# A change to a kernel

A Trainium2 kernel in Tile for eight cores. Each change is traced through the code before it is run; then its result is given, and at the end why.

## The inputs

From the reference program:

~~~python
kernel_name = 'mk_decoder_postln_d1_seqx_r4_52bafe'
~~~

The reference program's inputs, by name, type and shape, before any split over the cores:

~~~text
x: bfloat16 [2, 1024, 256]
ctx_1024: bfloat16 [2, 64, 256]
L0_attn_W_in: bfloat16 [256, 64]
L0_attn_b_in: bfloat16 [64]
L0_attn_W_gate: bfloat16 [256, 256]
L0_attn_b_gate: bfloat16 [256]
L0_attn_W_out: bfloat16 [256, 256]
L0_attn_b_out: bfloat16 [256]
L0_attn_A: bfloat16 [64, 64]
L0_attn_Bm: bfloat16 [64, 64]
L0_attn_C: bfloat16 [256, 64]
L0_attn_D: bfloat16 [256, 64]
L0_xattn_Wq: bfloat16 [256, 256]
L0_xattn_bq: bfloat16 [256]
L0_xattn_Wk: bfloat16 [256, 256]
L0_xattn_bk: bfloat16 [256]
L0_xattn_Wv: bfloat16 [256, 256]
L0_xattn_bv: bfloat16 [256]
L0_xattn_Wo: bfloat16 [256, 256]
L0_xattn_bo: bfloat16 [256]
L0_ffn_Wr: bfloat16 [256, 8]
L0_ffn_br: bfloat16 [8]
L0_ffn_W_up: bfloat16 [4, 256, 682]
L0_ffn_b_up: bfloat16 [4, 682]
L0_ffn_W_down: bfloat16 [8, 682, 256]
L0_ffn_b_down: bfloat16 [8, 256]
~~~

## The kernel

This version passes the check below.

~~~python
import numpy as np
import ml_dtypes
import concourse.bass as bass
from concourse import mybir
from concourse.replica_groups import get_cc_xor_peer_info
A = mybir.AluOpType
ACTF = mybir.ActivationFunctionType
AX = mybir.AxisListType
ET = mybir.EngineType
dt = mybir.dt
F32 = dt.float32
BF = dt.bfloat16
GROUPS = [list(range(8))]
EPS = 1e-5
F = 682
CAP = 256.0
ROUNDS = 6
def input_shard_spec():
    return {
        "x": ("core_a", ("core_b", "hbm"), None),
        "ctx_1024": ("core_a", None, None),
    }
def _tables():
    ident = np.eye(128, dtype=np.float32)
    ones = np.ones((128, 128), np.float32)
    mask = np.zeros((128, 8), np.float32)
    for p in range(128):
        mask[p, p // 16] = 0.25
    selc = np.zeros((128, 16), np.float32)
    for p in range(128):
        selc[p, p % 16] = 1.0
    small = np.concatenate([ident, ones, mask, selc], 1)
    sel = np.zeros((16, 1024), np.float32)
    for b in range(8):
        for m in range(128):
            sel[2 * b + m // 64, b * 128 + m] = -1.0
    pm = np.zeros((8, 64, 24), np.float32)
    for c in range(8):
        for d in range(3):
            j = c - 1 - d
            if j >= 0 and j // 4 == c // 4:
                pm[c, :, d * 8 + j] = 1.0
    f = np.zeros((ROUNDS, 16))
    df = np.zeros((ROUNDS, 16))
    i = np.arange(16)
    f[0] = 2.0 ** (-64 + 4 * (i + 1))
    f[1] = 2.0 ** (4 * (i + 1) / 17.0)
    w = 2.0 ** (4 / 17.0) - 1
    for r in range(2, ROUNDS):
        f[r] = 1 + w * (i + 1) / 17.0
        w = w / 17.0 * (1 + 2.0 ** -16)
    for r in range(ROUNDS):
        df[r] = f[r] - np.concatenate([[2.0 ** -64 if r == 0 else 1.0], f[r][:-1]])
    add = np.concatenate([np.tile((f[2:] - 1).T, (8, 1)), np.tile(df[2:].reshape(1, -1), (128, 1))], 1)
    tf = np.concatenate([np.tile(f.T, (8, 1)), np.tile(df.reshape(1, -1), (128, 1)), add], 1)
    bf = ml_dtypes.bfloat16
    return small.astype(bf), sel.astype(bf), pm.astype(bf), tf.astype(np.float32)
def kernel(tc, ins, outs):
    nc = tc.nc
    out = outs[0]
    small_np, sel_np, pm_np, f32_np = _tables()
    small_d = nc.inline_tensor(small_np, name="tab_small")
    sel_d = nc.inline_tensor(sel_np, name="tab_sel")
    pm_d = nc.inline_tensor(pm_np, name="tab_pm")
    f32_d = nc.inline_tensor(f32_np, name="tab_f32")
    V, S, G, T = nc.vector, nc.scalar, nc.gpsimd, nc.tensor
    NTF = f32_np.shape[1]
    with tc.sbuf_pool(name="sbuf", bufs=1) as sb, tc.psum_pool(name="ps", bufs=7) as pp, tc.psum_pool(name="pd", bufs=1) as pd:
        def t_(shape, dtype, name):
            return sb.tile(shape, dtype, name=name)
        def ps(shape, dtype=F32):
            return pp.tile(shape, dtype, name="bank", tag="bank")
        def mm(o, lhsT, rhs, start, stop):
            T.matmul(o, lhsT=lhsT, rhs=rhs, start=start, stop=stop, skip_group_check=True)
        def flat(ap):
            return ap.rearrange("p a b -> p (a b)")
        x_sb = t_([128, 2, 256], BF, "x_sb")
        tab = t_([128, 280], BF, "tab")
        win = t_([128, 2, 64], BF, "win")
        ch1 = t_([64, 128], BF, "ch1")
        bm = t_([128, 64], BF, "bm")
        cd = t_([128, 2, 128], BF, "cd")
        wg = t_([128, 2, 256], BF, "wg")
        wo1 = t_([128, 2, 256], BF, "wo1")
        ctx = t_([64, 256], BF, "ctx")
        wq = t_([128, 2, 256], BF, "wq")
        wk = t_([128, 2, 256], BF, "wk")
        wv = t_([128, 2, 256], BF, "wv")
        wo2 = t_([128, 2, 256], BF, "wo2")
        wr = t_([128, 2, 8], BF, "wr")
        wup = t_([128, 4, 2, F], BF, "wup")
        wdn = t_([128, 4, 5, 2, 256], BF, "wdn")
        wdl = t_([128, 8, 256], BF, "wdl")
        wupl = t_([128, 2, 2, 128], BF, "wupl")
        brow = t_([26, 128], BF, "brow")
        bul = t_([2, 128], BF, "bul")
        brw = t_([128, 5, 256], BF, "brw")
        pm = t_([64, 3, 8], BF, "pm")
        zz = t_([128, 512], BF, "zz")
        V.memset(zz[:], 0.0)
        V.memset(brw[:, 3], 0.0)
        sel = t_([128, 1024], BF, "sel")
        G.memset(sel[:], 0.0)
        tf = t_([128, NTF], F32, "tf")
        def kt(a):
            return a[:, :].rearrange("(k p) f -> p k f", p=128)
        def row(a):
            return a[:].unsqueeze(0)
        ld = nc.sync.dma_start
        ld(out=ch1[:, 0:64], in_=ins["L0_attn_A"][:, :])
        ld(out=tab[:], in_=small_d[:, :])
        ld(out=x_sb[:], in_=ins["x"][0].rearrange("(t p) h -> p t h", p=128))
        ld(out=bm[64:128, :], in_=ins["L0_attn_Bm"][:, :])
        ld(out=win[:], in_=kt(ins["L0_attn_W_in"]))
        ld(out=brw[0:1, 3, 0:64], in_=row(ins["L0_attn_b_in"]))
        ld(out=cd[:, :, 0:64], in_=kt(ins["L0_attn_C"]))
        ld(out=cd[:, :, 64:128], in_=kt(ins["L0_attn_D"]))
        ld(out=wg[:], in_=kt(ins["L0_attn_W_gate"]))
        pid = nc.sync.partition_id()
        ld(out=pm[:], in_=pm_d[bass.ds(pid, 1), :, :].rearrange("o p f -> (o p) f"))
        ld(out=ctx[:], in_=ins["ctx_1024"][0])
        ld(out=wk[:], in_=kt(ins["L0_xattn_Wk"]))
        ld(out=wv[:], in_=kt(ins["L0_xattn_Wv"]))
        ld(out=wo1[:], in_=kt(ins["L0_attn_W_out"]))
        V.memset(bul[:], 0.0)
        for h in (42, 106):
            V.memset(bul[:, h:h + 1], 1.28125)
        V.memset(brw[:, 0:3], 0.0)
        V.memset(brw[:, 4], 0.0)
        orow = t_([128, 128], BF, "orow")
        V.memset(orow[:], 1.0)
        gd = nc.gpsimd.dma_start
        gd(out=brow[0:2, :], in_=ins["L0_attn_b_gate"][:].rearrange("(k p) -> k p", p=128))
        gd(out=brow[2:4, :], in_=ins["L0_xattn_bq"][:].rearrange("(k p) -> k p", p=128))
        gd(out=brow[4:6, :], in_=ins["L0_xattn_bk"][:].rearrange("(k p) -> k p", p=128))
        gd(out=brow[6:26, :], in_=ins["L0_ffn_b_up"][:, 0:640].rearrange("g (k p) -> g k p", p=128))
        for h in range(2):
            gd(out=bul[:, 64 * h:64 * h + 42], in_=ins["L0_ffn_b_up"][:, 640:F].rearrange("(q h) f -> h q f", h=2)[h])
        for h in range(2):
            gd(out=brw[64 * h:64 * h + 1, 0, :], in_=row(ins["L0_attn_b_out"]))
        gd(out=brw[0:1, 1, :], in_=row(ins["L0_xattn_bv"]))
        gd(out=brw[0:1, 2, :], in_=row(ins["L0_xattn_bo"]))
        ld(out=wq[:], in_=kt(ins["L0_xattn_Wq"]))
        ld(out=sel[0:16], in_=sel_d[:, :])
        ld(out=wo2[:], in_=kt(ins["L0_xattn_Wo"]))
        ld(out=brw[0:1, 4, 0:8], in_=row(ins["L0_ffn_br"]))
        ld(out=wr[:], in_=kt(ins["L0_ffn_Wr"]))
        ld(out=tf[:], in_=f32_d[:, :])
        ident = tab[:, 0:128]
        ones = tab[:, 128:256]
        hmask = tab[:, 256:264]
        selc = tab[:, 264:280]
        i64 = tab[0:64, 0:64]
        i64h = tab[64:128, 64:128]
        e_send = t_([64, 16], BF, "e_send")
        e_recv = t_([64, 8, 16], BF, "e_recv")
        p_send = t_([128, 256], F32, "p_send")
        p_recv = t_([128, 256], F32, "p_recv")
        th_send = t_([128, 8], F32, "th_send")
        th_recv = t_([128, 8, 8], F32, "th_recv")
        o_send = t_([128, 2, 256], BF, "o_send")
        o_recv = [t_([128, 8, 256], BF, f"o_recv{i}") for i in range(2)]
        neghalf = t_([128, 1], F32, "neghalf")
        V.memset(neghalf[:], -0.5)
        epst = t_([128, 1], F32, "epst")
        V.memset(epst[:], EPS)
        vbd = t_([128, 8, 34], BF, "vbd")
        V.memset(e_send[:], 0.0)
        V.memset(vbd[:], 0.0)
        V.memset(vbd[0:64, :, 16:17], 1.0)
        V.memset(vbd[64:128, :, 33:34], 1.0)
        mid = [t_([128, 5, 256], BF, f"mid{g}") for g in range(4)]
        midl = [t_([128, 256], BF, f"midl{g}") for g in range(2)]
        V.memset(th_send[:], 0.0)
        mxt = [t_([128, 128], BF, f"mx{t}") for t in range(2)]
        for t in range(2):
            G.memset(mxt[t][:], 0.0)
        with tc.collective(replica_groups=GROUPS,
                           shared_outs=[e_recv[:], p_recv[:], th_recv[:], o_recv[0][:], o_recv[1][:]], sems=5) as cc:
            s_e, s_p, s_t, s_o0, s_o1 = cc.sems
            s_o = [s_o0, s_o1]
            def aux():
                return pd.tile([128, 512], F32, name="dm", tag="dm")
            dm_ps = aux()
            def warm(n):
                mm(dm_ps[:, 0:n], zz[:, 0:128], zz[:, 0:n], True, True)
            man = tc.manual_schedule(engines={ET.PE, ET.Activation, ET.DVE, ET.Pool, ET.SP})
            man.__enter__()
            identf = t_([128, 128], F32, "identf")
            pw = t_([64, 4, 64], BF, "pw")
            tri = t_([64, 2, 64], BF, "tri")
            tru = {4: tri[:, 0], 16: tri[:, 1], 64: pw[:, 3]}
            aa = {1: ch1[:, 0:64], 64: pw[:, 1], 128: pw[:, 2]}
            att = {1: ch1[:, 64:128]}
            for n in (2, 4, 8, 16, 32, 256):
                aa[n] = t_([64, 64], BF, f"a{n}")[:]
            for n in (2, 4, 8, 16, 32, 64, 128, 256, 512):
                att[n] = t_([64, 64], BF, f"at{n}")[:]
            def chain(n):
                p0 = ps([64, 64])
                mm(p0[:], att[n], aa[n], True, True)
                V.tensor_copy(aa[2 * n], p0[:])
                p1 = ps([64, 64])
                mm(p1[:], aa[n], att[n], True, True)
                S.activation(att[2 * n], p1[:], ACTF.Copy)
            def triple(n):
                p_ = ps([64, 64])
                mm(p_[:], att[n], aa[2 * n], True, True)
                V.tensor_copy(tru[n], p_[:])
            G.tensor_copy(pw[:, 0], i64)
            G.tensor_copy(identf[:], ident)
            G.memset(wupl[:], 0.0)
            dumb = t_([128, 1], F32, "dumb")
            S.activation(dumb[:], neghalf[:], ACTF.Tanh)
            ta_ps = ps([64, 64], BF)
            T.transpose(ta_ps[:], aa[1], i64)
            V.tensor_copy(att[1], ta_ps[:])
            xT = t_([128, 2, 256], BF, "xT")
            def x_t(k):
                xt_ps = ps([128, 256], BF)
                for t in range(2):
                    T.transpose(xt_ps[:, t * 128:(t + 1) * 128], x_sb[:, t, k * 128:(k + 1) * 128], ident)
                if k == 0:
                    V.tensor_copy(xT[:, k], xt_ps[:])
                else:
                    S.activation(xT[:, k], xt_ps[:], ACTF.Copy)
            tb_ps = ps([64, 64], BF)
            T.transpose(tb_ps[:], bm[64:128, :], i64h)
            gt = t_([64, 5, 64], BF, "gt")
            S.activation(gt[:, 0], tb_ps[:], ACTF.Copy)
            chain(1)
            x_t(0)
            x_t(1)
            ba = t_([128, 4, 64], BF, "ba")
            b0_ps = ps([128, 64])
            mm(b0_ps[64:128], gt[:, 0], aa[1], True, True)
            S.activation(ba[64:128, 1], b0_ps[64:128], ACTF.Copy)
            b1_ps = ps([64, 64])
            mm(b1_ps[:], aa[1], gt[:, 0], True, True)
            V.tensor_copy(gt[:, 1], b1_ps[:])
            ut = t_([128, 256], BF, "ut")
            u_ps = [ps([128, 128]), ps([128, 128])]
            for h in range(2):
                hs = slice(h * 128, (h + 1) * 128)
                mm(u_ps[h][64:128, :], win[:, 0], xT[:, 0, hs], True, False)
                mm(u_ps[h][64:128, :], win[:, 1], xT[:, 1, hs], False, False)
                mm(u_ps[h][64:128, :], brw[:, 3, 0:64], ones, False, True)
            chain(2)
            V.tensor_copy(ut[64:128, 0:128], u_ps[0][64:128, :])
            S.activation(ut[64:128, 128:256], u_ps[1][64:128, :], ACTF.Copy)
            b2_ps = ps([128, 2, 64])
            mm(b2_ps[64:128, 0], gt[:, 0], aa[2], True, False)
            mm(b2_ps[64:128, 1], gt[:, 1], aa[2], False, True)
            V.tensor_copy(ba[64:128, 2:4], b2_ps[64:128])
            u4a = ut[:].rearrange("p (c i) -> p c i", i=4)
            u4 = u4a[64:128]
            def blocks(p_, src, ws, dst):
                for i in (3, 2, 1, 0):
                    mm(p_[:], ws[i], src[:, :, i], i == 3, i == 0)
                V.tensor_copy(dst, p_[:])
            cdT = t_([128, 256], BF, "cdT")
            cd_ps = ps([128, 256], BF)
            for d in range(2):
                T.transpose(cd_ps[:, d * 128:(d + 1) * 128], cd[:, d], ident)
            chain(4)
            S.activation(cdT[:], cd_ps[:], ACTF.Copy, scale=0.5)
            e1 = t_([64, 64], BF, "e1")
            blocks(ps([64, 64]), u4, [ba[64:128, 3], ba[64:128, 2], ba[64:128, 1], bm[64:128, :]], e1[:])
            e1v = e1[:].rearrange("p (c i) -> p c i", i=4)
            chain(8)
            triple(4)
            g_ps = ps([64, 3, 64])
            mm(g_ps[:, 0], aa[2], gt[:, 0], True, False)
            mm(g_ps[:, 1], aa[2], gt[:, 1], False, False)
            mm(g_ps[:, 2], aa[1], att[2], False, True)
            bcol = t_([128, 28], F32, "bcol")
            b_ps = ps([128, 32], BF)
            T.transpose(b_ps[:, 0:26], brow[:], ident[0:26, 0:26])
            T.transpose(b_ps[:, 26:28], bul[:], ident[0:2, 0:2])
            V.tensor_copy(bcol[:], b_ps[:, 0:28])
            bg2 = t_([128, 2], F32, "bg2")
            V.tensor_scalar(bg2[:], bcol[:, 0:2], 0.5, None, A.mult)
            chain(16)
            e2 = t_([64, 16], BF, "e2")
            blocks(ps([64, 16]), e1v, [tru[4], aa[8], aa[4], i64], e2[:])
            e2v = e2[:].rearrange("p (c i) -> p c i", i=4)
            triple(16)
            chain(32)
            V.tensor_copy(gt[:, 2:5], g_ps[:])
            h_ps = ps([128, 128])
            h3_ps, h2_ps = h_ps[0:64, 0:4], h_ps[0:64, 16:32]
            h1_ps = [h_ps[0:64, 64:128], h_ps[64:128, 64:128]]
            def local(p_, ev, w1, w2, start):
                pv = p_.rearrange("p (b j) -> p b j", j=4)
                mm(pv[:, :, 1:4], i64, ev[:, :, 0:3], start, False)
                mm(pv[:, :, 2:4], w1, ev[:, :, 0:2], False, False)
                mm(pv[:, :, 3:4], w2, ev[:, :, 0:1], False, False)
            for h in range(2):
                local(h1_ps[h], e1v, aa[4], aa[8], True)
            blocks(ps([64, 4]), e2v, [tru[16], aa[32], aa[16], i64], e_send[:, 0:4])
            cc.remote_dma_broadcast_einops(e_recv[:], e_send[:], remote_sem=s_e, repeat="R p f -> S p R f")
            local(h2_ps, e2v, aa[16], aa[32], False)
            dl_ps = ps([64, 128], BF)
            T.transpose(dl_ps[:], cd[:, 1, 64:128], ident)
            dT = t_([64, 128], BF, "dT")
            V.tensor_scalar(dT[:], dl_ps[:], 0.5, None, A.mult)
            bc = t_([128, 4, 256], BF, "bc")
            DS = [slice(0, 128), slice(128, 256)]
            LO, HI = slice(0, 64), slice(64, 128)
            bcp = {}
            def bcs(k):
                bcp[k] = p_ = ps([128, 256])
                for d, (a, b) in enumerate(((LO, HI), (HI, LO))):
                    mm(p_[a, DS[d]], [att[1], att[2], gt[:, 4], att[4]][k], cdT[0:64, DS[d]], d == 0, d == 1)
                    mm(p_[b, DS[d]], gt[:, k], cdT[0:64, DS[d]], d == 0, d == 1)
            def bce(k):
                p_ = bcp[k]
                if k % 2:
                    S.activation(bc[:, k], p_[:], ACTF.Copy)
                elif k:
                    V.tensor_copy(bc[:, k], p_[:])
                else:
                    S.activation(bc[LO, k, DS[0]], p_[LO, DS[0]], ACTF.Copy)
                    S.activation(bc[HI, k, DS[1]], p_[HI, DS[1]], ACTF.Copy)
                    V.tensor_tensor(bc[HI, k, DS[0]], p_[HI, DS[0]], cdT[HI, DS[0]], A.add)
                    V.tensor_tensor(bc[LO, k, DS[1]], p_[LO, DS[1]], dT[:], A.add)
            chain(64)
            bcs(0)
            bce(0)
            ul_ps = ps([64, 256])
            mm(ul_ps[:], i64h, ut[64:128, :], True, True)
            S.activation(ut[0:64, :], ul_ps[:], ACTF.Copy)
            e3 = e_send
            mm(h3_ps[:, 1:4], i64, e3[:, 0:3], False, False)
            mm(h3_ps[:, 2:4], aa[64], e3[:, 0:2], False, False)
            mm(h3_ps[:, 3:4], aa[128], e3[:, 0:1], False, False)
            chain(128)
            triple(64)
            bcs(1)
            bcs(2)
            p5 = ps([64, 64])
            mm(p5[:], aa[256], att[256], True, True)
            S.activation(att[512], p5[:], ACTF.Copy)
            w3 = [t_([64, 4, 64], BF, f"w3_{d}") for d in range(2)]
            kbd = t_([128, 2, 8, 64], BF, "kbd")
            kT = t_([128, 2, 64], BF, "kT")
            kp = []
            def ctx_k():
                for d in range(2):
                    k_ps = ps([128, 64])
                    for k in range(2):
                        mm(k_ps[:], wk[:, k, d * 128:(d + 1) * 128], ctxT[:, k, 0], k == 0, k == 1)
                    kp.append(k_ps)
            def mk_kbd(d):
                    G.tensor_tensor(kbd[:, d], kT[:, d].unsqueeze(1).to_broadcast([128, 8, 64]),
                                    hmask.unsqueeze(2).to_broadcast([128, 8, 64]), A.mult)
            def wcarry(d, n):
                p_ = ps([64, 256])
                mm(p_[:], att[n], flat(pw[:]), True, True)
                if d == 0:
                    V.tensor_copy(flat(w3[d][:]), p_[:])
                else:
                    S.activation(flat(w3[d][:]), p_[:], ACTF.Copy)
            bce(2)
            cc.wait_inc(s_e, 16, acquire=[e_recv[:]])
            c_ps = ps([64, 8])
            for i, w in ((3, i64), (2, aa[64]), (1, aa[128]), (0, tru[64])):
                mm(c_ps[:], w, e_recv[:, :, i], i == 3, i == 0)
            sm = t_([64, 3, 8], F32, "sm")
            V.tensor_tensor(sm[:], c_ps[:].unsqueeze(1).to_broadcast([64, 3, 8]), pm[:], A.mult)
            s3 = t_([64, 3], BF, "s3")
            with nc.allow_low_precision("one non-zero term"):
                V.tensor_reduce(s3[:], sm[:], AX.X, A.add)
            wcarry(0, 256)
            wcarry(1, 512)
            bce(1)
            bcs(3)
            bce(3)
            y_ps = [ps([128, 256]) for d in range(2)]
            yv = [y_ps[d][:].rearrange("p (c i) -> p c i", i=4) for d in range(2)]
            def y_local(ks):
                for k in ks:
                    for d, r in enumerate((HI, LO)):
                        if k == 0:
                            mm(y_ps[d][:], bc[r, 0, DS[d]], ut[r, :], True, False)
                        else:
                            mm(yv[d][:, :, k:4], bc[r, k, DS[d]], u4a[r, :, 0:4 - k], False, False)
            tg = t_([128, 2, 256], BF, "tg")
            gp = {}
            def gate_mm(d, ks=range(2)):
                if 0 in ks:
                    gp[d] = ps([128, 256])
                for k in ks:
                    mm(gp[d][:], wg[:, k, d * 128:(d + 1) * 128], xT[:, k], k == 0, k == 1)
            def gate_act(d):
                S.activation(tg[:, d], gp[d][:], ACTF.Tanh, bias=bg2[:, d:d + 1], scale=0.5)
            def ctx_v():
                vv_ps = ps([128, 256])
                for k in range(2):
                    mm(vv_ps[:], ctxT[:, k].rearrange("p a b -> p (a b)"), wv[:, k], k == 0, False)
                mm(vv_ps[:], ones, brw[:, 1], False, True)
                vv3 = vv_ps[:].rearrange("p (b c) -> p b c", c=32)
                def evac():
                    S.activation(vbd[0:64, :, 0:16], vv3[0:64, :, 0:16], ACTF.Copy)
                    S.activation(vbd[64:128, :, 17:33], vv3[64:128, :, 16:32], ACTF.Copy)
                return evac
            scrap = t_([64, 128], BF, "scrap")
            ld(out=scrap[:], in_=e_recv[:].rearrange("p a b -> p (a b)"))
            for g in range(4):
                ld(out=wup[:, g], in_=ins["L0_ffn_W_up"][g].rearrange("(k p) f -> p k f", p=128))
                for e in range(2):
                    ld(out=wdn[:, g, :, e, :],
                       in_=ins["L0_ffn_W_down"][2 * g + e, 0:640, :].rearrange("(t p) h -> p t h", p=128))
                if g == 0:
                    for q in range(4):
                        h = 64 * (q % 2)
                        ld(out=wdl[h:h + 42, 2 * q:2 * q + 2],
                           in_=ins["L0_ffn_W_down"][2 * q:2 * q + 2, 640:F, :].rearrange("e p h -> p e h"))
                    for h in range(2):
                        ld(out=wdl[64 * h + 42:64 * h + 43].rearrange("p (a g j) c -> p g a (j c)", g=2, j=2)[:, h],
                           in_=ins["L0_ffn_b_down"][:, :].rearrange("(a g j) c -> g a (j c)", g=2, j=2)[h].unsqueeze(0))
            cx_ps = ps([128, 2, 64], BF)
            for k in range(2):
                T.transpose(cx_ps[:, k], ctx[:, k * 128:(k + 1) * 128], i64)
            ctxT = t_([128, 2, 2, 64], BF, "ctxT")
            S.activation(ctxT[:], cx_ps[:].unsqueeze(2).to_broadcast([128, 2, 2, 64]), ACTF.Copy)
            for d in range(3):
                for b in range(4):
                    w = pw[:, b] if d == 0 else w3[d - 1][:, b]
                    mm(h3_ps[:, b:b + 1], w, s3[:, d:d + 1], False, d == 2 and b == 3)
            h3 = t_([64, 4], BF, "h3")
            V.tensor_copy(h3[:], h3_ps)
            y_local((0, 1))
            h2v = h2_ps.rearrange("p (b j) -> p b j", j=4)
            for j, w in enumerate((i64, aa[16], aa[32], tru[16])):
                mm(h2v[:, :, j], w, h3[:], False, j == 3)
            h2 = t_([64, 16], BF, "h2")
            V.tensor_copy(h2[:], h2_ps)
            y_local((2, 3))
            ctx_k()
            for j, w in enumerate((i64, aa[4], aa[8], tru[4])):
                for h in range(2):
                    mm(h1_ps[h].rearrange("p (b j) -> p b j", j=4)[:, :, j], w, h2[:], False, j == 3)
            h1 = t_([128, 64], BF, "h1")
            V.tensor_copy(h1[:], h_ps[:, 64:128])
            gate_mm(0)
            gate_act(0)
            for i in range(4):
                for d, r in enumerate((LO, HI)):
                    mm(yv[d][:, :, i], bc[r, i, DS[d]], h1[r], False, i == 3)
            gate_mm(1)
            gate_act(1)
            S.preload_act_table_set("natural_log_exp_and_others")
            def ln_stats(src):
                st = sb.tile([128, 6], F32, name="st", bufs=6)
                mv = sb.tile([128, 2], F32, name="mv", bufs=6)
                V.bn_stats(st[:], src)
                V.bn_aggr(mv[:], st[:])
                return mv
            def ln_rstd(mv):
                lv = sb.tile([128, 1], F32, name="lv", bufs=6)
                rs = sb.tile([128, 1], F32, name="rs", bufs=6)
                S.activation(lv[:], mv[:, 1:2], ACTF.Ln, bias=epst[:])
                S.activation(rs[:], lv[:], ACTF.Exp, scale=-0.5)
                return rs
            def ln_nm(mv, rs):
                nm = sb.tile([128, 1], F32, name="nm", bufs=4)
                G.tensor_scalar(nm[:], mv[:, 0:1], rs[:], -1.0, A.mult, A.mult)
                return nm
            def ln_apply(src, dst, mv, rs, on_act):
                if not on_act:
                    V.tensor_scalar(dst, src, mv[:, 0:1], rs[:], A.subtract, A.mult)
                else:
                    nm = ln_nm(mv, rs)
                    S.activation(dst, src, ACTF.Identity, bias=nm[:], scale=rs[:])
            def transpose_tok(src, dst, eng, dtype=BF, dst32=None):
                p_ = ps([128, 2, 128], dtype)
                for k in range(2):
                    T.transpose(p_[:, k], src[:, k * 128:(k + 1) * 128], ident if dtype == BF else identf[:])
                if dst32 is not None:
                    S.activation(dst32, p_[:], ACTF.Copy)
                if eng is V:
                    V.tensor_copy(dst, p_[:])
                else:
                    S.activation(dst, p_[:], ACTF.Copy)
            yg = t_([128, 2, 256], BF, "yg")
            x1 = t_([128, 2, 256], F32, "x1")
            x1T = t_([128, 2, 256], BF, "x1T")
            x2 = t_([128, 2, 256], F32, "x2")
            x2Tf = t_([128, 2, 256], F32, "x2Tf")
            wrf = t_([128, 2, 8], F32, "wrf")
            G.tensor_copy(wrf[:], wr[:])
            x2T = t_([128, 2, 256], BF, "x2T")
            qT = t_([128, 2, 256], BF, "qT")
            TS = [slice(0, 128), slice(128, 256)]
            TT = range(2)
            for d in range(2):
                V.scalar_tensor_tensor(yg[:, d], tg[:, d], 1.0, y_ps[d][:], A.add, A.mult)
            for d in range(2):
                V.tensor_scalar(kT[:, d], kp[d][:], bcol[:, 4 + d:5 + d], None, A.add)
                mk_kbd(d)
            r_ps = []
            for t in TT:
                r_ps.append(ps([128, 256]))
                mm(r_ps[t][:], ident, x_sb[:, t], True, False)
            for t, r in enumerate((LO, HI)):
                mm(r_ps[t][:], orow[r, :], brw[r, 0], False, False)
            for d in range(2):
                for t in TT:
                    mm(r_ps[t][:], yg[:, d, TS[t]], wo1[:, d], False, d == 1)
            v_evac = ctx_v()
            mv = [ln_stats(r_ps[t][:]) for t in TT]
            rs = [ln_rstd(mv[t]) for t in TT]
            for _ in range(2):
                warm(384)
            x1b = t_([128, 2, 256], BF, "x1b")
            x1lo = t_([128, 2, 256], BF, "x1lo")
            nms = [ln_nm(mv[t], rs[t]) for t in TT]
            for t in TT:
                ln_apply(r_ps[t][:], x1b[:, t], mv[t], rs[t], False)
            for t in TT:
                S.activation(x1[:, t], r_ps[t][:], ACTF.Identity, bias=nms[t][:], scale=rs[t][:])
            for t in TT:
                G.tensor_tensor(x1lo[:, t], x1[:, t], x1b[:, t], A.subtract)
            for t in TT:
                G.memset(o_recv[t][:].bitcast(F32), 0.0)
            transpose_tok(x1b[:, 0], x1T[:, :, TS[0]], V)
            warm(128)
            def qproj(t):
                for d in range(2):
                    q_ps = ps([128, 128])
                    for k in range(2):
                        mm(q_ps[:], wq[:, k, d * 128:(d + 1) * 128], x1T[:, k, TS[t]], k == 0, k == 1)
                    S.activation(qT[:, d, TS[t]], q_ps[:], ACTF.Identity, bias=bcol[:, 2 + d:3 + d])
            mx = mxt
            mT = [t_([128, 128], BF, f"mT{t}") for t in TT]
            pT = [t_([128, 8, 128], BF, f"pT{t}") for t in TT]
            def scores(t, d):
                s_ps = ps([128, 8, 64])
                mm(flat(s_ps[:]), qT[:, d, TS[t]], flat(kbd[:, d]), True, True)
                V.tensor_reduce(mx[t][:, d * 8:(d + 1) * 8], s_ps[:], AX.X, A.max)
            sp = {}
            def st_main(t, d):
                sp[t, d] = ps([128, 4, 128])
                for b in range(4):
                    mm(sp[t, d][:, b], flat(kbd[:, d, 2 * b:2 * b + 2]), qT[:, d, TS[t]], b == 0, False)
            def st_max(t, d):
                for b in range(4):
                    mm(sp[t, d][:, b], sel[:, (d * 4 + b) * 128:(d * 4 + b + 1) * 128], mT[t][:], False, b == 3)
                S.activation(pT[t][:, d * 4:(d + 1) * 4], sp[t, d][:], ACTF.Exp)
            def mx_t(t, eng):
                m_ps = ps([128, 128], BF)
                T.transpose(m_ps[:], mx[t][:], ident)
                if eng is V:
                    V.tensor_copy(mT[t][:], m_ps[:])
                else:
                    S.activation(mT[t][:], m_ps[:], ACTF.Copy)
            rc = [t_([128, 16], F32, f"rc{t}") for t in TT]
            on = [t_([128, 256], BF, f"on{t}") for t in TT]
            oT = [t_([128, 2, 128], BF, f"oT{t}") for t in TT]
            def pv(t):
                o_ps = ps([128, 16, 17])
                for b in range(8):
                    mm(flat(o_ps[:, 2 * b:2 * b + 2]), pT[t][:, b], vbd[:, b], b == 0, b == 7)
                V.reciprocal(rc[t][:], o_ps[:, :, 16])
                V.tensor_tensor(on[t][:].rearrange("p (a b) -> p a b", b=16), o_ps[:, :, 0:16],
                                rc[t][:].unsqueeze(2).to_broadcast([128, 16, 16]), A.mult)
            transpose_tok(x1b[:, 1], x1T[:, :, TS[1]], V)
            qproj(0)
            scores(0, 0)
            scores(0, 1)
            qproj(1)
            v_evac()
            scores(1, 0)
            scores(1, 1)
            mx_t(0, S)
            st_main(0, 0)
            st_main(0, 1)
            st_max(0, 0)
            st_max(0, 1)
            mx_t(1, V)
            st_main(1, 0)
            st_main(1, 1)
            st_max(1, 0)
            st_max(1, 1)
            pv(0)
            r2 = [None, None]
            def resid(t):
                r2[t] = ps([128, 256])
                mm(r2[t][:], ident, x1b[:, t], True, False)
                mm(r2[t][:], ident, x1lo[:, t], False, False)
                mm(r2[t][:], ones, brw[:, 2], False, False)
            resid(0)
            pv(1)
            transpose_tok(on[0][:], oT[0][:], S)
            resid(1)
            for d in range(2):
                mm(r2[0][:], oT[0][:, d], wo2[:, d], False, d == 1)
            transpose_tok(on[1][:], oT[1][:], V)
            for d in range(2):
                mm(r2[1][:], oT[1][:, d], wo2[:, d], False, d == 1)
            mv = [ln_stats(r2[t][:]) for t in TT]
            rs = [ln_rstd(mv[t]) for t in TT]
            for _ in range(4):
                warm(512)
            x2b = t_([128, 2, 256], BF, "x2b")
            for t in TT:
                ln_apply(r2[t][:], x2b[:, t], mv[t], rs[t], False)
            for t in TT:
                ln_apply(r2[t][:], x2[:, t], mv[t], rs[t], True)
            for t in TT:
                transpose_tok(x2b[:, t], x2T[:, :, TS[t]], V)
                warm(512)
            for t in TT:
                transpose_tok(x2[:, t], x2Tf[:, :, TS[t]], S, F32)
            lm = t_([128, 2], F32, "lm")
            le = t_([128, 2, 8], F32, "le")
            lsum = t_([128, 2], F32, "lsum")
            lr = t_([128, 2], F32, "lr")
            P16 = t_([128, 2, 128], F32, "P16")
            P = P16[:].rearrange("p t (e a) -> p t e a", a=16)[:, :, :, 0]
            l_ps = aux()[:, 0:16].rearrange("p (t e) -> p t e", t=2)
            def router():
                for t in TT:
                    mm(l_ps[:, t], ones, brw[:, 4, 0:8], t == 0, False)
                    for k in range(2):
                        mm(l_ps[:, t], x2Tf[:, k, TS[t]], wrf[:, k], False, k == 1)
                V.tensor_reduce(lm[:], l_ps, AX.X, A.max, negate=True)
                for t in TT:
                    S.activation(le[:, t], l_ps[:, t], ACTF.Exp, bias=lm[:, t:t + 1], accum_out=lsum[:, t:t + 1])
                V.reciprocal(lr[:], lsum[:])
                for t in TT:
                    V.tensor_scalar(P16[:, t].rearrange("p (e a) -> p e a", a=16),
                                    le[:, t].unsqueeze(2).to_broadcast([128, 8, 16]), lr[:, t:t + 1], None, A.mult)
            if True:
                ffo = t_([128, 2, 4, 256], BF, "ffo")
                acc = [t_([128, 256], F32, f"acc{t}") for t in TT]
                gtw = t_([128, 2, 8], F32, "gtw")
                B = [ps([128, 2, 256]) for _ in range(7)]
                pend = []
                def flush():
                    for o, i, b in pend:
                        S.activation(o, i, ACTF.Silu, bias=b)
                    pend.clear()
                def up(g, f, b, h=0, hold_=False):
                    for k in range(2):
                        mm(B[b][:, h], wup[:, g, k, f * 128:f * 128 + 128], x2T[:, k], h == 0 and k == 0, k == 1)
                    pend.append((mid[g][:, f], B[b][:, h], bcol[:, 6 + g * 5 + f:7 + g * 5 + f]))
                    if not hold_:
                        flush()
                def upl(q, b, h=0, hold_=False):
                    for k in range(2):
                        mm(B[b][:, h], wupl[:, q, k], x2T[:, k], h == 0 and k == 0, k == 1)
                    pend.append((midl[q][0:107], B[b][0:107, h], bcol[0:107, 26 + q:27 + q]))
                    if not hold_:
                        flush()
                for g in range(4):
                    G.tensor_copy(wupl[:, g // 2, :, 64 * (g % 2):64 * (g % 2) + 42], wup[:, g, :, 640:F])
                hold = {(0, 0): B[6], (0, 1): B[0], (1, 0): B[2], (1, 1): B[3], (2, 0): B[6], (3, 0): B[0], (2, 1): B[1]}
                half = [B[4][:, 0], B[5][:, 0]]
                def keep(g, t):
                    S.activation(flat(ffo[:, t, 2 * g:2 * g + 2]), flat(hold[g, t][:]), ACTF.Copy)
                def down(g, t, f):
                    mm(flat(hold[g, t][:]), mid[g][:, f, TS[t]], flat(wdn[:, g, f]), g % 2 == 0 and f == 0, g % 2 == 1 and f == 4)
                    if g == 1 and f == 4:
                        keep(g, t)
                def last(g, t):
                    m = midl[g // 2]
                    mm(flat(hold[g, t][:]), m[0:43, TS[t]], flat(wdl[0:43, 2 * g:2 * g + 2]), False, True)
                    m, w = m[64:107, TS[t]], wdl[64:107, 2 * g + 2:2 * g + 4]
                    if (g, t) == (2, 1):
                        for e in range(2):
                            mm(half[e], m, w[:, e], True, False)
                    else:
                        mm(flat(hold[g + 1, t][:]), m, flat(w), True, False)
                    if g == 0:
                        keep(g, t)
                def down1(e):
                    for f in range(5):
                        mm(half[e], mid[3][:, f, TS[1]], wdn[:, 3, f, e], False, f == 4)
                def combine(t, es):
                    for e in es:
                        src = (ffo[:, t, e] if e < 4 else hold[2, t][:, e - 4] if e < 6
                               else hold[3, 0][:, e - 6] if t == 0 else half[e - 6])
                        prev = x2[:, t] if e == 0 else acc[t][:]
                        V.scalar_tensor_tensor(acc[t][:], src, gtw[:, t, e:e + 1], prev, A.mult, A.add)
                gated = t_([128, 4, 256], F32, "gated")
                def side(es):
                    for e in es:
                        S.activation(gated[:, e], ffo[:, 1, e], ACTF.Identity, scale=gtw[:, 1, e:e + 1])
                        G.tensor_tensor(acc[1][:], gated[:, e], x2[:, 1] if e == 0 else acc[1][:], A.add)
                def gather(t):
                    for arm in tc.SwitchCoreId([ET.Pool], n=128):
                        r = arm.logical % 8
                        base = arm.logical - r
                        if r:
                            to = get_cc_xor_peer_info(arm.logical, r, node_id_4=arm.node_id_4)
                            cc.remote_dma(o_recv[t][:, r], o_send[:, t], remote_sem=s_o[t], pid=to.peer_pid,
                                          routing_id=to.peer_routing_id, dma_engine_mask=to.peer_dma_mask)
                        else:
                            n = sum(bin(get_cc_xor_peer_info(base + q, q, node_id_4=arm.node_id_4).peer_dma_mask).count("1")
                                    for q in range(1, 8))
                            cc.wait_inc(s_o[t], n, acquire=[o_recv[t][:]])
                def send_p():
                    pt_ps = aux()[:, 0:256]
                    for t in TT:
                        T.transpose(pt_ps[:, TS[t]], P16[:, t], identf[:])
                    V.tensor_copy(p_send[:], pt_ps)
                    cc.remote_dma_broadcast_einops(p_recv[:], p_send[:], remote_sem=s_p, rearrange="R (S a) f -> S (R a) f")
                    cc.wait_inc(s_p, 16, acquire=[p_recv[:]])
                    count(tf[:, 0:1])
                scr = t_([128, 256], BF, "scr")
                st8 = {}
                NA = ROUNDS - 2
                grid = t_([128, NA + 16 * NA], F32, "grid")
                def count(thr, dlt=None):
                    cnt = sb.tile([128, 1], BF, name="cnt", bufs=2)
                    with nc.allow_low_precision("counts to 256 are exact"):
                        if dlt is None:
                            V.tensor_scalar(scr[:], p_recv[:], thr, 0.0, A.is_ge, A.add, accum_out=cnt[:])
                        else:
                            V.scalar_tensor_tensor(scr[:], p_recv[:], dlt, thr.to_broadcast([128, 256]), A.subtract, A.is_ge,
                                                   accum_out=cnt[:])
                    st8["cnt"] = cnt
                def search(r):
                    c_ = aux()[:, 0:16]
                    mm(c_, st8["cnt"][:].to_broadcast([128, 128]), selc, True, True)
                    dlt = sb.tile([128, 1], F32, name="dlt", bufs=2)
                    junk = sb.tile([128, 16], F32, name="junk", bufs=2)
                    k = ROUNDS + 16 * r
                    inc = tf[:, k:k + 16] if r < 2 else grid[:, NA + 16 * (r - 2):NA + 16 * (r - 1)]
                    V.scalar_tensor_tensor(junk[:], c_, CAP, inc, A.is_ge, A.mult, accum_out=dlt[:])
                    lo = sb.tile([128, 1], F32, name="lo", bufs=3)
                    base = 2.0 ** -64 if r == 0 else 1.0
                    if r == ROUNDS - 1:
                        V.tensor_tensor(th_send[:, 0:1], dlt[:], st8["lo"][:], A.add)
                        cc.remote_dma_broadcast_einops(th_recv[:], th_send[:], remote_sem=s_t, repeat="R p f -> S p R f")
                        return
                    nxt = sb.tile([128, 1], F32, name="nxt", bufs=2)
                    if r < 2:
                        thr = sb.tile([128, 1], F32, name="thr", bufs=2)
                        V.tensor_scalar(thr[:], dlt[:], base, tf[:, 1:2] if r == 0 else st8["nxt"][:], A.add, A.mult)
                        count(thr[:])
                    else:
                        count(st8["nxt"][:], dlt[:])
                    if r == 0:
                        V.tensor_scalar(lo[:], dlt[:], base, None, A.add)
                        V.tensor_tensor(nxt[:], lo[:], tf[:, 2:3], A.mult)
                    elif r == 1:
                        V.tensor_scalar(lo[:], dlt[:], base, st8["lo"][:], A.add, A.mult)
                        V.tensor_scalar(grid[:], tf[:, NTF - NA * 17:NTF], lo[:], None, A.mult)
                        V.tensor_tensor(nxt[:], lo[:], grid[:, 1:2], A.add)
                    else:
                        V.tensor_tensor(lo[:], dlt[:], st8["lo"][:], A.add)
                        if r + 2 < ROUNDS:
                            V.tensor_tensor(nxt[:], lo[:], grid[:, r:r + 1], A.add)
                    st8["lo"], st8["nxt"] = lo, nxt
                def gates():
                    cc.wait_inc(s_t, 16, acquire=[th_recv[:]])
                    gm = t_([128, 2, 8], F32, "gm")
                    V.tensor_tensor(gm[:], P, th_recv[:, :, 0].unsqueeze(1).to_broadcast([128, 2, 8]), A.is_ge)
                    V.tensor_tensor(gtw[:], gm[:], P, A.mult)
                U = lambda g, bs: [(up, (g, f, b)) for f, b in enumerate(bs)]
                D = lambda g: [(down, (g, t, f)) for f in range(5) for t in TT]
                def mix(a, b, n, skip=0):
                    o = []
                    b = list(b)
                    for i, x in enumerate(a):
                        o.append(x)
                        if i % n == n - 1 and i > skip and b:
                            o.append(b.pop(0))
                    return o + b
                up(0, 0, 0, 0, True)
                up(0, 1, 0, 1, True)
                router()
                up(0, 2, 1, 0, True)
                up(0, 3, 1, 1, True)
                up(0, 4, 2, 0, True)
                upl(0, 2, 1, True)
                up(1, 0, 3, 0, True)
                up(1, 1, 3, 1, True)
                flush()
                send_p()
                up(1, 2, 4, 0, True)
                up(1, 3, 4, 1, True)
                flush()
                up(1, 4, 5)
                ops = mix(D(0) + [(last, (0, t)) for t in TT], U(2, (1, 2, 3, 4, 5)) + [(upl, (1, 1))], 2, 1) + mix(D(1), U(3, (4, 5, 1, 4, 5)), 2)
                ops += [(down, (2, 0, f)) for f in range(5)] + [(last, (2, 0))] + [(down, (3, 0, f)) for f in range(5)]
                ops += [(down, (2, 1, f)) for f in range(5)] + [(last, (2, 1))]
                ins_at = {}
                for r, i in enumerate((4, 9, 14, 18, 22, 26)):
                    ins_at[i] = lambda r=r: search(r)
                for i, (fn, a) in enumerate(ops):
                    if i in ins_at:
                        ins_at[i]()
                    fn(*a)
                    if (fn, a) == (down, (1, 1, 4)):
                        gates()
                        side(range(4))
                S.preload_act_table_set("natural_log_exp_and_others")
                down1(0)
                down1(1)
                combine(0, range(8))
                mv0 = ln_stats(acc[0][:])
                rs0 = ln_rstd(mv0)
                combine(1, (4, 5))
                ln_apply(acc[0][:], o_send[:, 0], mv0, rs0, True)
                gather(0)
                combine(1, (6, 7))
                mv1 = ln_stats(acc[1][:])
                rs1 = ln_rstd(mv1)
                ln_apply(acc[1][:], o_send[:, 1], mv1, rs1, False)
                gather(1)
                outr = out[:, :, :].rearrange("b (c t p) h -> t p (b c) h", t=2, p=128)
                for t in TT:
                    nc.sync.dma_start(out=outr[t, :, 0:1], in_=o_send[:, t:t + 1])
                    nc.sync.dma_start(out=outr[t, :, 1:4], in_=o_recv[t][:, 1:4])
                    (nc.scalar if t else nc.sync).dma_start(out=outr[t, :, 4:8], in_=o_recv[t][:, 4:8])
            man.__exit__(None, None, None)
~~~

## The check

Each version is built for the chip and then run in the instruction-level simulator with its race detector on. The run must end, and the outputs must be finite and agree with the reference within bounds. A version can fail by a data race, a semaphore race, a deadlock, NaN or inf, wrong values, a read of memory that it has not written, or a refusal by the build. The simulator fills memory that was never written with NaN and refuses most reads of bytes that still belong to an earlier tile. Tile gives a tile its slot at its first write; tiles of one tag take their slots in the order in which the code first writes them, while other ready work may be reordered; a deadlock over slots is found when the kernel is built.

## Change 1, to the kernel above

~~~diff
--- before.py
+++ after.py
@@ -337,7 +337,16 @@
             chain(128)
             triple(64)
             bcs(1)
-            bcs(2)
+            tg = t_([128, 2, 256], BF, "tg")
+            gp = {}
+            def gate_mm(d, ks=range(2)):
+                if 0 in ks:
+                    gp[d] = ps([128, 256])
+                for k in ks:
+                    mm(gp[d][:], wg[:, k, d * 128:(d + 1) * 128], xT[:, k], k == 0, k == 1)
+            def gate_act(d):
+                S.activation(tg[:, d], gp[d][:], ACTF.Tanh, bias=bg2[:, d:d + 1], scale=0.5)
+            gate_mm(1)
             p5 = ps([64, 64])
             mm(p5[:], aa[256], att[256], True, True)
             S.activation(att[512], p5[:], ACTF.Copy)
@@ -361,7 +370,6 @@
                     V.tensor_copy(flat(w3[d][:]), p_[:])
                 else:
                     S.activation(flat(w3[d][:]), p_[:], ACTF.Copy)
-            bce(2)
             cc.wait_inc(s_e, 16, acquire=[e_recv[:]])
             c_ps = ps([64, 8])
             for i, w in ((3, i64), (2, aa[64]), (1, aa[128]), (0, tru[64])):
@@ -373,9 +381,10 @@
                 V.tensor_reduce(s3[:], sm[:], AX.X, A.add)
             wcarry(0, 256)
             wcarry(1, 512)
+            gate_act(1)
             bce(1)
-            bcs(3)
-            bce(3)
+            bcs(2)
+            bce(2)
             y_ps = [ps([128, 256]) for d in range(2)]
             yv = [y_ps[d][:].rearrange("p (c i) -> p c i", i=4) for d in range(2)]
             def y_local(ks):
@@ -385,15 +394,6 @@
                             mm(y_ps[d][:], bc[r, 0, DS[d]], ut[r, :], True, False)
                         else:
                             mm(yv[d][:, :, k:4], bc[r, k, DS[d]], u4a[r, :, 0:4 - k], False, False)
-            tg = t_([128, 2, 256], BF, "tg")
-            gp = {}
-            def gate_mm(d, ks=range(2)):
-                if 0 in ks:
-                    gp[d] = ps([128, 256])
-                for k in ks:
-                    mm(gp[d][:], wg[:, k, d * 128:(d + 1) * 128], xT[:, k], k == 0, k == 1)
-            def gate_act(d):
-                S.activation(tg[:, d], gp[d][:], ACTF.Tanh, bias=bg2[:, d:d + 1], scale=0.5)
             def ctx_v():
                 vv_ps = ps([128, 256])
                 for k in range(2):
@@ -419,37 +419,38 @@
                     for h in range(2):
                         ld(out=wdl[64 * h + 42:64 * h + 43].rearrange("p (a g j) c -> p g a (j c)", g=2, j=2)[:, h],
                            in_=ins["L0_ffn_b_down"][:, :].rearrange("(a g j) c -> g a (j c)", g=2, j=2)[h].unsqueeze(0))
-            cx_ps = ps([128, 2, 64], BF)
-            for k in range(2):
-                T.transpose(cx_ps[:, k], ctx[:, k * 128:(k + 1) * 128], i64)
-            ctxT = t_([128, 2, 2, 64], BF, "ctxT")
-            S.activation(ctxT[:], cx_ps[:].unsqueeze(2).to_broadcast([128, 2, 2, 64]), ACTF.Copy)
             for d in range(3):
                 for b in range(4):
                     w = pw[:, b] if d == 0 else w3[d - 1][:, b]
                     mm(h3_ps[:, b:b + 1], w, s3[:, d:d + 1], False, d == 2 and b == 3)
             h3 = t_([64, 4], BF, "h3")
             V.tensor_copy(h3[:], h3_ps)
-            y_local((0, 1))
+            y_local((0,))
+            bcs(3)
+            bce(3)
             h2v = h2_ps.rearrange("p (b j) -> p b j", j=4)
             for j, w in enumerate((i64, aa[16], aa[32], tru[16])):
                 mm(h2v[:, :, j], w, h3[:], False, j == 3)
             h2 = t_([64, 16], BF, "h2")
             V.tensor_copy(h2[:], h2_ps)
-            y_local((2, 3))
-            ctx_k()
+            y_local((1, 2))
+            cx_ps = ps([128, 2, 64], BF)
+            for k in range(2):
+                T.transpose(cx_ps[:, k], ctx[:, k * 128:(k + 1) * 128], i64)
+            ctxT = t_([128, 2, 2, 64], BF, "ctxT")
+            S.activation(ctxT[:], cx_ps[:].unsqueeze(2).to_broadcast([128, 2, 2, 64]), ACTF.Copy)
             for j, w in enumerate((i64, aa[4], aa[8], tru[4])):
                 for h in range(2):
                     mm(h1_ps[h].rearrange("p (b j) -> p b j", j=4)[:, :, j], w, h2[:], False, j == 3)
             h1 = t_([128, 64], BF, "h1")
             V.tensor_copy(h1[:], h_ps[:, 64:128])
+            y_local((3,))
             gate_mm(0)
             gate_act(0)
             for i in range(4):
                 for d, r in enumerate((LO, HI)):
                     mm(yv[d][:, :, i], bc[r, i, DS[d]], h1[r], False, i == 3)
-            gate_mm(1)
-            gate_act(1)
+            ctx_k()
             S.preload_act_table_set("natural_log_exp_and_others")
             def ln_stats(src):
                 st = sb.tile([128, 6], F32, name="st", bufs=6)
@@ -525,7 +526,7 @@
             for t in TT:
                 G.memset(o_recv[t][:].bitcast(F32), 0.0)
             transpose_tok(x1b[:, 0], x1T[:, :, TS[0]], V)
-            warm(128)
+            warm(256)
             def qproj(t):
                 for d in range(2):
                     q_ps = ps([128, 128])
@@ -567,6 +568,7 @@
                                 rc[t][:].unsqueeze(2).to_broadcast([128, 16, 16]), A.mult)
             transpose_tok(x1b[:, 1], x1T[:, :, TS[1]], V)
             qproj(0)
+            warm(384)
             scores(0, 0)
             scores(0, 1)
             qproj(1)
~~~

### Trace

1. Hunks in order.
 - Hunk 1: `bcs(2)` leaves its place. `tg`, `gp`, `gate_mm` and `gate_act` are defined earlier, and `gate_mm(1)` is issued there (tag "bank", [128,256] F32).
 - Hunk 2: `bce(2)` before `cc.wait_inc(s_e, 16, ...)` goes.
 - Hunk 3: `gate_act(1)` follows `wcarry(1, 512)`. `bcs(2)`/`bce(2)` take the place of `bcs(3)`/`bce(3)`.
 - Hunk 4: the old `tg`/gate definitions go.
 - Hunk 5: `y_local` is split into (0), (1,2), (3). `bcs(3)`/`bce(3)` follow `y_local((0,))`. `cx_ps`/`ctxT` move after `y_local((1, 2))`. `ctx_k()` moves after the last `yv` matmuls. The old `gate_mm(1)`/`gate_act(1)` go.
 - Hunks 6 and 7: `warm(128)` becomes `warm(256)`, and `warm(384)` is added after `qproj(0)`.

2. Are the early gate's operands written? `gate_mm(1)` reads `wg`, loaded by DMA near the top, and `xT`, filled by `x_t(0)` and `x_t(1)` after `chain(1)`. `gate_act(1)` reads `bg2[:, 1:2]`, written by `V.tensor_scalar(bg2[:], ...)` before `chain(16)`. `tg` is one tile declared once, and `yg` later reads both of its halves. The activation is PSUM to SBUF in bf16 with a float32 bias, as legal as before. Every source precedes its reader.

3. Is each `bc[:, k]` written before `y_local` reads it? k=0: `bce(0)` and the copy into `ut[0:64, :]` precede. k=1: `bce(1)` follows `gate_act(1)`. k=2: `bce(2)` follows it. k=3: `bce(3)` comes after `y_local((0,))`, while k=3 is read only in `y_local((3,))`. The last loop reads i=0..3, all done. `bcs(2)` uses `gt[:, 4]` and `gt[:, 2]`, `bcs(3)` uses `att[4]` and `gt[:, 3]`; all exist since `V.tensor_copy(gt[:, 2:5], g_ps[:])` and `chain(2)`.

4. Can seven "bank" slots run out? Live tiles, counted at allocations:
 - `p5`: `h_ps`, `bcp[1]`, `gp[1]`, `p5` = 4.
 - `c_ps` and the two `wcarry` tiles: at most 6 even if none were yet evacuated (`h_ps`, `bcp[1]`, `gp[1]` plus three).
 - `bcs(2)`: `h_ps` and itself once the previous evacuations run.
 - `y_local((0,))`: `h_ps`, `y_ps` x2; then `bcp[3]` = 4.
 - `cx_ps`: 4; `gate_mm(0)`: `y_ps` x2 and `gp[0]`, with `h_ps` ending at `h1`.
 - `ctx_k`: `y_ps` x2, `kp` x2 = 4, then two `r_ps` and `vv_ps` at most 7, with `yg` and `kT` freeing four of them before `r_ps`.

 No allocation waits on something later in the code.

5. Does any cross-engine wait form a cycle? Activation runs the `w3[1]` copy, `gate_act(1)`, `bce(1)`; each needs only earlier work. PE's later `bcs(2)` needs a slot released by an earlier evacuation. DVE's `bce(2)` follows `sm`, `s3` and the `w3[0]` copy. The remote wait on `s_e` keeps its place and count of 16, and the send to it precedes. `gate_mm(1)` does not read `e_recv`. No cycle closes.

6. Is accumulation in `y_ps` intact? `y_local((0,))` starts each bank over all 256 columns, so its bits are set; later k add. `bcs(3)`, the transposes and `gate_mm(0)` open groups between, but each in its own bank. The Trainium skill (PSUM page) limits `first_mm` clearing to the output's bank, so none reaches `y_ps`. `h_ps` keeps its write order.

7. Could row tiles collide in one bank? `y_ps[0]` is fed from HI rows by `y_local` and from LO rows in the last loop. `y_local((3,))` is now closer to that loop. The PSUM page warns that different row tiles writing one bank × quadrant collide. Between them sits `gate_mm(0)`, two matmuls with K=128 that occupy both row halves, and the tensor page states that matmuls start and complete in program order. The intervening full-row matmuls were the last ones before the loop in the old code too. This closes at `gate_mm(0)`.

8. Do the moved context lines keep their sources? `ctxT` is written before `ctx_k()` and `ctx_v()`; `kp` is filled before `V.tensor_scalar(kT[:, d], kp[d][:], ...)`. `gate_act(0)` and `gate_act(1)` both precede `S.preload_act_table_set(...)`, so Tanh is not run after that switch.

9. Are the warm calls in bounds? `zz` is [128,512], `dm_ps` is [128,512] F32, one bank, and n=256 or 384 fits. The next `dm` tile, `l_ps`, is first written in `router()`, after the last `warm`. PE alone writes `dm_ps`; nothing reads it.

10. Weighing: no fault was found. The riskiest new access is `y_local((3,))` near the LO/HI-swapped `yv` matmuls, closed by the full-row `gate_mm(0)`; next is `gp[1]` held across the remote wait, closed by the slot count in step 4. The arithmetic is the same. Forecast: the version passes.

Verdict before the run: it passes the check (chance of passing: 90 in 100).

### Result

The version failed with a data race.

~~~text
concourse.bass_interp.WorkerRaceCondition: Worker process crashed during simulation: 2 (exit code 1), 3 (exit code 1), 4 (exit code 1), 5 (exit code 1), 6 (exit code 1), 7 (exit code 1), 8 (exit code 1)
Worker 2 raised bass_rust.PsumBankConflict: PSUM bank conflict (core 1): PE WRITE(bank_431) and the earlier PE WRITE(bank_431) both use PSUM bank 3, partitions 0-31, and nothing orders them: the earlier instruction is PE instruction #252 and engine PE is only synchronized with PE instructions through #250. PSUM collision: two Tensor Engine matmuls from different row tiles (stationary operands at SBUF partitions 64 and 0, tiling mode 64x128) write the same PSUM bank quadrant (partitions 0-127 and 0-127) without ordering. The PE array runs different row tiles of one tiling mode concurrently; on  [cut]
Prior Instruction I-500 :  PE Matmult out=[dt.float32@bank_431_set+3:[[256, 128], [4, 64]]] in=[dt.bfloat16@ut_257_set+16384:[[256, 64], [4, 64]], dt.bfloat16@bc_360_set+66304:[[1024, 64], [1, 128]]] start_tensor_calc=False stop_tensor_calc=False tile_size=(64, 128) tile_position=(64, 0) ldweights=False  layer=timed_kernel
Current Instruction I-506 :  PE Matmult wait:S[DVE_88]>=47 out=[dt.float32@bank_431_set:[[256, 128], [4, 64]]] in=[dt.bfloat16@h1_498_set:[[64, 64], [1, 64]], dt.bfloat16@bc_360_set:[[1024, 64], [1, 128]]] start_tensor_calc=False stop_tensor_calc=False tile_size=(64, 128) tile_position=(0, 0) ldweights=False  layer=timed_kernel
Prior Instruction Traceback:
File "kernel.py", line 447, in kernel
y_local((3,))
File "kernel.py", line 396, in y_local
mm(yv[d][:, :, k:4], bc[r, k, DS[d]], u4a[r, :, 0:4 - k], False, False)
File "kernel.py", line 74, in mm
T.matmul(o, lhsT=lhsT, rhs=rhs, start=start, stop=stop, skip_group_check=True)
~~~

## Trying a fix

The message, cut after "concurrently; on", pairs I-500, the k=3, d=0 matmul of `y_local((3,))` (row tile 64, `ut`), with I-506, the loop's i=0 matmul on `h1` (row tile 0), both in `bank_431`. Step 7 relied on `gate_mm(0)`, but queue order does not separate row tiles. The only wait shown is I-506's, DVE_88>=47, likely the copy into `h1`. That copy follows the `h1_ps` matmuls. Formerly `y_local((2, 3))` preceded them, so the wait covered it. Hunk 5 put `y_local((3,))` after them: the earlier matmul is #252, while PE is synchronized only through #250. The d=1 pair has the same slip with rows swapped. A repair is `y_local((3,))` ahead of the `h1_ps` matmuls; directly after `ctxT` this keeps the split and `bcs(3)` where the change placed them.

~~~diff
--- before.py
+++ after.py
@@ -440,4 +440,5 @@
             ctxT = t_([128, 2, 2, 64], BF, "ctxT")
             S.activation(ctxT[:], cx_ps[:].unsqueeze(2).to_broadcast([128, 2, 2, 64]), ACTF.Copy)
+            y_local((3,))
             for j, w in enumerate((i64, aa[4], aa[8], tru[4])):
                 for h in range(2):
@@ -445,5 +446,4 @@
             h1 = t_([128, 64], BF, "h1")
             V.tensor_copy(h1[:], h_ps[:, 64:128])
-            y_local((3,))
             gate_mm(0)
             gate_act(0)
~~~

The `h1` copy waits for `h1_ps` matmuls that now follow every `y_local`, so the final loop's wait orders both swapped row-tile pairs. `bce(3)` is already issued before the moved call, which allocates nothing, so the order of first writes in the seven slots stays the same. Within each y bank all `y_local` calls use one row tile. A second fault behind the first, in the moved context or gate work, is the remaining risk, and looks small. Chance of passing: 92 in 100.

The patched version passed the check.

The run confirms that with `y_local((3,))` ahead of the `h1_ps` matmuls no race is reported and the values agree; the patched version was not run on a chip. The patch cures the fault through an existing wait. It gives up `y_local((3,))` as PE work issued behind the `h1_ps` matmuls, while DVE copies `h1`. Directly after `y_local((1, 2))` would also do by the code. No other hunk was tested alone.

## Why change 1 failed

The deciding rule is the Trainium skill's, on its PSUM page: different row tiles may not access one PSUM bank at the same time, and software must order them. Before the change the wait on `V.tensor_copy(h1[:], h_ps[:, 64:128])` did so, since that copy awaits matmuls queued behind `y_local((2, 3))`.

The PSUM page measured such collisions as error 1004, or silently wrong sums. Whether the two full-row matmuls in between avert it on a chip was not tried: neither version was run on one.

The trace in hindsight. Step 7 found the right pair, `y_local((3,))` against the swapped loop, and then closed it on "This closes at `gate_mm(0)`". It took full-row matmuls in between, together with matmuls that "start and complete in program order", for ordering between row tiles. The tensor page that makes that statement also shows row tiles overlapping, with starts about 4 ns apart.

Step 7 also leaned on the old code, where `gate_mm(0)` came just before the loop too, without asking what else protected that order. Following the loop's operand `h1` back to its copy, and from there to the matmuls that the copy awaits, would have shown that the moved call fell outside that wait. The patched version puts it back inside.

Step 10 repeats the closure. Steps 5 and 10 speak of the `s_e` wait without saying what waits: `cc.wait_inc` holds no engine and makes later accesses of `e_recv`, here the `c_ps` matmuls and the DMA into `scrap`, wait. That `gp[1]` is held across it is still true, since `gate_act(1)` follows the `w3[1]` copy, whose matmul is queued on PE behind the `c_ps` matmuls.

To carry over. When a change moves matmuls of one row tile and another row tile writes the same PSUM bank and quadrant, find the semaphore wait that stands between the two and check that it still covers the earlier writes; full-row matmuls in between do not satisfy this checker.
